# A change to a kernel

A Trainium2 kernel in raw Bass. Each change is traced through the code before it is run; then its result is given, and at the end why.

## The inputs

From the reference program:

~~~python
kernel_name = 'mk_conv_seq_d4_conv_nchw512_r2_d4b286'
~~~

The reference program's inputs, by name, type and shape:

~~~text
x: float32 [1, 256, 32, 32]
L0_conv_w_qkv: float32 [384, 256]
L0_conv_w_proj: float32 [256, 128]
L0_conv_b_proj: float32 [256]
L0_conv_pos_bias: float32 [1, 8, 16, 16]
L0_conv_gamma: float32 [256]
L0_conv_beta: float32 [256]
L1_conv_gn_gamma: float32 [256]
L1_conv_gn_beta: float32 [256]
L1_conv_wq: float32 [256, 256]
L1_conv_bq: float32 [256]
L1_conv_wk: float32 [256, 256]
L1_conv_bk: float32 [256]
L1_conv_wv: float32 [256, 256]
L1_conv_bv: float32 [256]
L1_conv_wo: float32 [256, 256]
L1_conv_bo: float32 [256]
L2_conv_gamma: float32 [256]
L2_conv_beta: float32 [256]
L2_conv_w_qkv: float32 [768, 256]
L2_conv_b_qkv: float32 [768]
L2_conv_w_proj: float32 [256, 256]
L2_conv_b_proj: float32 [256]
L3_conv_Wq: float32 [128, 256]
L3_conv_bq: float32 [128]
L3_conv_Wk: float32 [128, 256]
L3_conv_bk: float32 [128]
L3_conv_Wv: float32 [256, 256]
L3_conv_bv: float32 [256]
L3_conv_Ws: float32 [32, 256]
L3_conv_bs: float32 [32]
L3_conv_We: float32 [32, 256]
L3_conv_be: float32 [32]
~~~

## The kernel

This version passes the check below. Parts that the changes do not touch are left out, as marked.

~~~python
from contextlib import ExitStack
import concourse.bass as bass
from concourse import mybir
F32 = mybir.dt.float32
F32R = mybir.dt.float32r
ALU = mybir.AluOpType
ACT = mybir.ActivationFunctionType
AX = mybir.AxisListType
P = 128
C = 256
KC = C // P
N = 1024
HALF = 512
NH = 8
TILES = N // P
DP = 32
LEAD = (16, 12, 12)
LAG = 2
STEPS = NH * TILES
E_BUFS = 4
LAYERS = 3
HEAD_DIM = (16, 32, 32)
POS_ROWS = 4
SPLIT_ROWS = tuple(3 * d + (POS_ROWS if d == 16 else 0) for d in HEAD_DIM)
SHIFT_ROW = P - 2
RING = 3
REC_PARTS = 8
NORM_GROUP = 8
EPS_LN = 1e-5
EPS_GN = (None, 1e5, 1e-5)
L3_COLS = 128 + 128 + 256 + 32
L3_DIM = 32
RES = 16
W_COLS = (3 * 128 + C, 4 * C, 4 * C)
def attention_chain(nc, x, w0, w1, w2, w3, pos_bias, cols, row3, out):
    ctx = ExitStack()
    with ctx:
        def sb(name, shape, dt=F32):
            return ctx.enter_context(nc.sbuf_tensor(name, shape, dt))
        def sem(name):
            return ctx.enter_context(nc.semaphore(name))
        X = sb("X", [P, KC, N])
        XN = sb("XN", [P, KC, N])
# ... lines 44 to 48 left out
        q_stack = sb("q_stack", [P, NH, N], F32R)
        k_stack = sb("k_stack", [P, NH, N], F32R)
        V = sb("V", [P, TILES, NH * DP])
        E = sb("E", [P, E_BUFS, N])
        ones = sb("ones", [P, P])
        att = sb("att", [P, KC, N])
        pv_sb = sb("pv_sb", [P, 2, HALF])
        den_sb = sb("den_sb", [P, 2, HALF])
        rec_sb = sb("rec_sb", [P, HALF])
        W = [sb(f"W{l}", [P, KC, W_COLS[l]]) for l in range(LAYERS)]
        W3 = sb("W3", [P, KC, L3_COLS + L3_DIM])
        col = sb("col", [P, 40])
        max16 = sb("max16", [P, 2, 2 * TILES])
        negmax = sb("negmax", [P, 2, TILES])
        mH = sb("mH", [TILES, 2, P], F32R)
        mL = sb("mL", [TILES, 2, P], F32R)
        ident = sb("ident", [P, P])
# ... lines 66 to 75 left out
        obias = sb("obias", [P, KC])
        eps = sb("eps", [P, 3])
        posH = sb("posH", [NH, N], F32R)
        posL = sb("posL", [NH, N], F32R)
        bias3 = sb("bias3", [P, L3_COLS])
        gate = sb("gate", [P, 4, TILES])
        energy = sb("energy", [P, 3, KC, L3_DIM])
        esum = sb("esum", [P, 3, KC])
        pos_v = E[0:NH, 1, 0:HALF].rearrange("p (y x) -> p y x", x=RES)
        pos_t = E[0:NH, 1, HALF:N].rearrange("p (y x) -> p y x", x=RES)
        pos_in = E[0:NH, 3, 0:RES * RES].rearrange("p (y x) -> p y x", x=RES)
        Ke = att[0:L3_DIM, 0, :]
        attT = att[0:L3_DIM, 1, 0:C]
        pos = att[0:NH, 0, :]
        QKV3 = E[:, :, :].rearrange("p a (b n) -> p (a b) n", n=HALF)
        QS3 = V[:, :, 0:L3_DIM]
        QK3 = V[:, :, P:2 * P]
        S = ctx.enter_context(nc.psum_tensor("S", [P, 2 * RING, HALF], F32))
        B = S[:, 0:RING, :]
        A = S[:, RING:2 * RING, :]
        PV = ctx.enter_context(nc.psum_tensor("PV", [P, HALF], F32))
        M = ctx.enter_context(nc.psum_tensor("M", [P, HALF], F32))
        B_PROJ, GAM, BET = [(0, 1), (12, 13), (24, 25)], [(2, 3), (14, 15), (26, 27)], [(4, 5), (16, 17), (28, 29)]
        BQ, BK, BV = [None, (6, 7), (18, 19)], [None, (8, 9), (20, 21)], [None, (10, 11), (22, 23)]
        BE = 30
        x_in, cols_in, w_in, w_v, pos_dma, row_in, out_dma = ([sem(f"x_in{i}") for i in range(2)], sem("cols_in"),
                                                         [sem(f"w_in{l}") for l in range(4)], sem("w_v"),
                                                         sem("pos_dma"), sem("row_in"), sem("out_dma"))
        const_set, ones_set, v_ones = sem("const_set"), sem("ones_set"), sem("v_ones")
        pool_chain, dve_chain, act_chain = sem("pool_chain"), sem("dve_chain"), sem("act_chain")
# ... lines 106 to 118 left out
        out_done, x_ready = sem("out_done"), sem("x_ready")
        stats_in, stat_ready, stat_done = sem("stats_in"), sem("stat_ready"), sem("stat_done")
        sd_ready = sem("sd_ready")
        vb_done = sem("vb_done")
        ln_in, ln_done, sq_ready = sem("ln_in"), sem("ln_done"), sem("sq_ready")
        rstd_ready, ln_scaled, ln_out, eps_read = sem("rstd_ready"), sem("ln_scaled"), sem("ln_out"), sem("eps_read")
        t_done, t_used, qs_ready, en_done, gate_sums, max_ready = sem("t_done"), sem("t_used"), sem("qs_ready"), sem("en_done"), sem("gate_sums"), sem("max_ready")
        attn3, at_done, at_used, ke_done, ke_used, vo_done, fin_ready = (sem("attn3"), sem("at_done"), sem("at_used"),
            sem("ke_done"), sem("ke_used"), sem("vo_done"), sem("fin_ready"))
        UNITS = [[("q", 0, 0), ("q", 0, 1), ("k", 0, 0), ("k", 0, 1), ("v", 0, 4), ("v", 4, 4)]]
        for _ in range(2):
            UNITS.append([("q", 0, 0), ("q", 0, 1), ("k", 0, 0), ("k", 0, 1)] + [("v", t, 2) for t in (0, 2, 4, 6)]
                         + [("q", 1, 0), ("q", 1, 1), ("k", 1, 0), ("k", 1, 1)])
        UNIT0 = [sum(len(u) for u in UNITS[:l]) for l in range(LAYERS)]
        QK0 = [sum(sum(x[0] != "v" for x in u) for u in UNITS[:l]) for l in range(LAYERS)]
        def qk_index(l, n):
            return QK0[l] + sum(x[0] != "v" for x in UNITS[l][:n])
        LATE = [{}, {8: 8, 9: 9, 10: 10, 11: 11}, {8: 8, 9: 9, 10: 10, 11: 11}]
        STACK_DMAS = 6
        def stack_count(l):
            return 16 * STACK_DMAS * (l + 1)
        REC_LAYER = 3 * REC_PARTS + 3
        def rec_count(l, h):
            return l * REC_LAYER + (REC_PARTS * (h // 2 + 1) if h < 6 else 3 * REC_PARTS + (1 if h == 6 else 3))
        def score_unit(i):
            return i // (2 * TILES), i // 2 % TILES, i % 2
        ROWS_STEP = (2, 4, 4)
        p0 = SPLIT_ROWS[0] - POS_ROWS
        UNIT_ORDER = (0, 2, 1, 3)
        QUARTER = HALF // 2
        block = ctx.enter_context(nc.Block())
        def head_source(l, h):
            return (0, 16 * h) if l == 0 else (h // 4, DP * (h % 4))
        def load_stack(eng, l, h, operands="qk"):
            c, p = head_source(l, h)
            rows = HEAD_DIM[l]
            for name in operands:
                stack, parts = (q_stack, (qH, qH, qL)) if name == "q" else (k_stack, (kH, kL, kH))
                for blk, src in enumerate(parts):
                    eng.dma_start(stack[rows * blk:rows * (blk + 1), h, :].bitcast(F32),
                                  src[p:p + rows, c, :].bitcast(F32)).then_inc(stack_dma[h], 16)
        @block.sync
        def _(sp):
            sp.dma_start(W[0][:, :, 0:2 * P], w0[:, :, 0:2 * P]).then_inc(w_in[0], 16)
            for half in range(2):
                sp.dma_start(X[:, :, HALF * half:HALF * (half + 1)],
                             x[:, :, HALF * half:HALF * (half + 1)].rearrange("c p n -> p c n")).then_inc(x_in[half], 16)
            sp.dma_start(W[0][:, :, 2 * P:], w0[:, :, 2 * P:]).then_inc(w_v, 16)
            sp.dma_start(W[1][:, :, :], w1).then_inc(w_in[1], 16)
            sp.dma_start(W[2][:, :, :], w2).then_inc(w_in[2], 16)
            sp.dma_start(W3[:, :, :], w3).then_inc(w_in[3], 16)
            sp.dma_start(bias3[:, :], row3.to_broadcast([P, L3_COLS])).then_inc(row_in, 16)
            for part, src in enumerate((posH, posL)):
                sp.wait_ge(pos_ready, part + 1)
                if part == 0:
                    sp.wait_ge(stacks_clear, 3)
                for dst, r in ((q_stack, p0 + 2 + part), (k_stack, p0 + part)):
                    sp.dma_start(dst[r:r + 1, :, :].bitcast(F32), src[:, :].bitcast(F32)).then_inc(pos_rows, 16)
            def shift_rows(l, h):
                n = l * NH + h
                sp.wait_ge(rows_used, 2 * (n + 1))
                for r, src in ((0, mH), (1, mL)):
                    row = SHIFT_ROW + r
                    sp.dma_start(q_stack[row:row + 1, h, :].bitcast(F32)
                                 .rearrange("o (t c) -> o t c", t=TILES),
                                 src[:, n % 2, :].bitcast(F32)).then_inc(shift_dma[n % 2], 16)
            for l in range(LAYERS):
                if l:
                    sp.wait_ge(b_done, 2 * STEPS * l)
                for part, name in enumerate("qk"):
                    sp.wait_ge(split_ready, QK0[l] + 2 * (part + 1))
                    load_stack(sp, l, 0, name)
                load_stack(sp, l, 1)
                for h in range(NH):
                    if h + 2 == 4 and l:
                        sp.wait_ge(split_ready, QK0[l] + 8)
                    if h + 2 < NH:
                        load_stack(sp, l, h + 2)
                    shift_rows(l, h)
            for n in range(4):
                sp.wait_ge(fin_ready, n + 1)
                sp.dma_start(out[n // 2, :, HALF * (n % 2):HALF * (n % 2 + 1)],
                             XN[:, n // 2, HALF * (n % 2):HALF * (n % 2 + 1)]).then_inc(out_dma, 16)
            sp.wait_ge(out_dma, 64)
        @block.gpsimd
        def _(pool):
            pool.dma_start(pos_in[:, :, :], pos_bias[0]).then_inc(pos_dma, 16)
            pool.memset(ones[:, :], 1.0).then_inc(ones_set, 1)
            pool.memset(k_stack[:, :, :].bitcast(F32), 0.0).then_inc(stacks_clear, 1)
            pool.memset(ident[:, :], 0.0).then_inc(pool_chain, 1)
            pool.memset(group_avg[:, :], 1.0 / NORM_GROUP).then_inc(pool_chain, 1)
            pool.memset(chan_avg[:, :], 1.0 / C).then_inc(const_set, 1)
            pool.memset(gather[:, :], 0.0).then_inc(pool_chain, 1)
            pool.memset(eps[:, 0:1], EPS_LN).then_inc(const_set, 1)
            pool.memset(eps[:, 1:2], EPS_GN[1]).then_inc(const_set, 1)
            pool.memset(eps[:, 2:3], EPS_GN[2]).then_inc(const_set, 1)
            pool.wait_ge(pool_chain, 3)
            pool.affine_select(out=ident[:, :], in_=ident[:, :], compare_op=ALU.not_equal, fill=1.0, base=0,
                               pattern=[[-1, P]], channel_multiplier=1).then_inc(const_set, 1)
            for par in range(2):
                for part in range(2):
                    out_cols = gather[:, 64 * part:64 * (part + 1)].rearrange("p (g j) -> p g j", j=DP)
                    pool.affine_select(out=out_cols, in_=out_cols, compare_op=ALU.not_equal, fill=1.0,
                                       base=-64 * par - DP // 2 * part, pattern=[[-DP, 2], [part - 1, DP]],
                                       channel_multiplier=1).then_inc(pool_chain, 1)
                if par == 0:
                    pool.wait_ge(pool_chain, 5)
            pool.memset(spare[:, 0:1], 0.0).then_inc(const_set, 1)
            ga = group_avg[:, :].rearrange("p (g j) -> p g j", j=NORM_GROUP)
            pool.affine_select(out=ga, in_=ga, compare_op=ALU.is_ge, fill=0.0, base=0,
                               pattern=[[-NORM_GROUP, P // NORM_GROUP], [0, NORM_GROUP]],
                               channel_multiplier=1).then_inc(pool_chain, 1)
            pool.wait_ge(pool_chain, 8)
            pool.affine_select(out=ga, in_=ga, compare_op=ALU.is_ge, fill=0.0, base=NORM_GROUP - 1,
                               pattern=[[NORM_GROUP, P // NORM_GROUP], [0, NORM_GROUP]],
                               channel_multiplier=-1).then_inc(const_set, 1)
            pool.memset(V[:, :, :], 1.0).then_inc(v_ones, 1)
            pool.wait_ge(stacks_clear, 3)
            for dst, r in ((q_stack, p0), (k_stack, p0 + 2), (k_stack, SHIFT_ROW)):
                pool.dma_start(dst[r:r + 2, :, :].bitcast(F32), ones[:, :]).then_inc(one_rows_in, 16)
            for l in range(LAYERS):
                for unit in LATE[l].values():
                    kind, c, half = UNITS[l][unit]
                    i, cols_ = qk_index(l, unit), slice(HALF * half, HALF * (half + 1))
                    pool.wait_ge(proj_used, UNIT0[l] + unit + 1)
                    pool.wait_ge(split_ready, i)
                    pool.tensor_tensor((qL if kind == "q" else kL)[:, c, cols_], q_full[:, i % 4, :],
                                       (qH if kind == "q" else kH)[:, c, cols_].bitcast(F32),
                                       ALU.subtract).then_inc(split_ready, 1)
                for h in range(NH):
                    n = l * NH + h
                    r = 64 * (h % 2)
                    last = h == NH - 1
                    if last:
                        pool.wait_ge(rec_ready, rec_count(l, h) - 1)
                    else:
                        pool.wait_ge(rec_ready, rec_count(l, h))
                    if h == 0 and l:
                        pool.wait_ge(out_done, 4 * l)
                    wide = QUARTER if last else HALF
                    for half in range(2):
                        src = slice(r + DP * half, r + DP * half + DP)
                        pool.tensor_tensor(att[DP * (h % 4):DP * (h % 4) + DP, h // 4, HALF * half:HALF * half + wide],
                                           pv_sb[src, h // 2 % 2, 0:wide], rec_sb[src, 0:wide], ALU.mult).then_inc(att_ready, 1)
        @block.scalar
        def _(act):
# ... lines 265 to 269 left out
            def link(ins):
                chain[0] += 1
                ins.then_inc(act_chain, 1)
                act.wait_ge(act_chain, chain[0])
# ... lines 274 to 302 left out
            def probabilities(l, i):
                h, t, half = score_unit(i)
                g, v = l * STEPS + i // 2, 2 * l * STEPS + i
                if g >= E_BUFS and half == 0:
                    act.wait_ge(pv_done, g + 1 - E_BUFS)
                act.wait_ge(b_done, v + 1)
                act.activation(E[:, g % E_BUFS, HALF * half:HALF * (half + 1)], B[:, v % RING, :],
                               ACT.Exp).then_inc(e_ready, 1)
            def sums_out(h):
                act.wait_ge(pv_done, TILES * (h + 1))
                if h:
                    act.wait_ge(gathered, h)
                act.activation(sums_sb[:, :], PV[:, :], ACT.Copy).then_inc(sums_ready, 1)
            def pv_out(l, h):
                n = l * NH + h
# ... lines 318 to 329 left out
                slot = h // 2 % 2
                act.activation(den_sb[r:r + 64, slot, :], bank[64:128, :], ACT.Copy).then_inc(pv_used, 1)
                act.activation(pv_sb[r:r + 64, slot, :], bank[0:64, :], ACT.Copy).then_inc(pv_used, 1)
            for l in range(LAYERS):
                if l == 1:
                    for i, u in enumerate(UNIT_ORDER):
                        cs = slice(HALF * (u % 2), HALF * (u % 2 + 1))
                        act.wait_ge(ln_in, i + 1)
                        act.activation(XN[:, u // 2, cs], att[:, u // 2, cs], ACT.Square).then_inc(sq_ready, 1)
                    act.wait_ge(ln_done, 3)
                    act.activation(rstd8[:, 0, :], M[:, 8:8 + TILES], ACT.Sqrt, bias=eps[:, 0:1]).then_inc(sd_ready, 1)
                    for i, u in enumerate(UNIT_ORDER):
                        c, cs = u // 2, slice(HALF * (u % 2), HALF * (u % 2 + 1))
                        act.wait_ge(ln_scaled, i + 1)
                        act.activation(X[:, c, cs], X[:, c, cs], ACT.Identity, scale=col[:, GAM[0][c]:GAM[0][c] + 1],
                                       bias=col[:, BET[0][c]:BET[0][c] + 1]).then_inc(ln_out, 1)
                if l:
                    act.wait_ge(stat_done, 2 * l)
                    act.activation(gsmall[:, 4, :], M[:, 4:6], ACT.Sqrt,
                                   bias=eps[:, l:l + 1]).then_inc(sd_ready, 1)
                    act.activation(spare[:, 1:2], eps[:, 0:1], ACT.Exp).then_inc(eps_read, 1)
                    act.wait_ge(qbias_set, l)
                for n in range(len(UNITS[l])):
# ... lines 353 to 368 left out
                if l < 2:
                    if l == 0:
                        act.wait_ge(const_set, 7)
                    else:
                        act.wait_ge(eps_read, 2)
                    act.activation(spare[:, 0:1], eps[:, 0:1], ACT.Sqrt).then_inc(eps_read, 1)
            act.wait_ge(row_in, 16)
            for c in range(2):
                act.wait_ge(ke_done, c + 1)
                act.activation(Ke[:, HALF * c:HALF * (c + 1)], S[0:L3_DIM, 2 + 3 * c, :], ACT.Identity,
                               bias=col[0:L3_DIM, BE:BE + 1]).then_inc(ke_used, 1)
            act.wait_ge(gate_sums, TILES)
            act.activation(gate[:, 1, :], gate[:, 0, :], ACT.Exp, scale=-1.0 / 128).then_inc(sd_ready, 1)
            act.wait_ge(max_ready, 1)
            for c in range(KC):
                act.activation(energy[:, 0, c, :], M[:, L3_DIM * c:L3_DIM * (c + 1)], ACT.Exp,
                               bias=esum[:, 0, c:c + 1], accum_out=esum[:, 1, c:c + 1]).then_inc(sd_ready, 1)
        @block.vector
        def _(dve):
            chain = [0]
            def link(ins):
                chain[0] += 1
                ins.then_inc(dve_chain, 1)
                dve.wait_ge(dve_chain, chain[0])
            dve.memset(q_stack[:, 0:NH // 2, :].bitcast(F32), 0.0).then_inc(stacks_clear, 1)
            dve.wait_ge(pos_dma, 16)
            pv_rows = pos_v[:, :, :].rearrange("p (y two) x -> p y two x", two=2)
# ... lines 396 to 412 left out
            dve.wait_ge(pos_ready, 1)
            dve.tensor_tensor(posL[:, :], pos, posH[:, :].bitcast(F32), ALU.subtract).then_inc(pos_ready, 1)
            dve.wait_ge(cols_in, 16)
            def split(l, n):
                kind, c, half = UNITS[l][n]
                i = qk_index(l, n)
                cols_ = slice(HALF * half, HALF * (half + 1))
                dve.wait_ge(proj_used, UNIT0[l] + n + 1)
                if n not in LATE[l].values():
                    dve.tensor_copy((qH if kind == "q" else kH)[:, c, cols_], q_full[:, i % 4, :]).then_inc(high_ready, 1)
                    dve.wait_ge(high_ready, 4 * l + n + 1)
                dve.tensor_tensor((qL if kind == "q" else kL)[:, c, cols_], q_full[:, i % 4, :],
                                  (qH if kind == "q" else kH)[:, c, cols_].bitcast(F32),
                                  ALU.subtract).then_inc(split_ready, 1)
            def maxima(l, i):
                h, t, half = score_unit(i)
# ... lines 429 to 432 left out
                dve.tensor_reduce(max16[:, n % 2, half * TILES + t:half * TILES + t + 1],
                                  A[:, u % RING, :], AX.X, ALU.max, negate=True).then_inc(a_used, 1)
                if t == TILES - 1 and half == 1:
                    dve.wait_ge(a_used, u + 1)
# ... lines 437 to 440 left out
            def max_rows(l, h):
                n = l * NH + h
                dve.wait_ge(rows_done, n + 1)
                if n >= 2:
                    dve.wait_ge(shift_dma[n % 2], 32 * (n // 2))
                dve.tensor_copy(mH[:, n % 2, :], M[0:TILES, 0:P]).then_inc(rows_used, 1)
                dve.wait_ge(rows_used, 2 * n + 1)
                dve.tensor_tensor(mL[:, n % 2, :], M[0:TILES, 0:P], mH[:, n % 2, :].bitcast(F32),
                                  ALU.subtract).then_inc(rows_used, 1)
            def reciprocals(l, pair, part):
                n = l * NH + 2 * pair
                if part == 0:
                    dve.wait_ge(pv_used, 2 * (n + 2))
                    dve.wait_ge(att_ready, 2 * n)
                    if l and pair == 0:
                        dve.wait_ge(att_tail, 2 * l)
                cs = slice(HALF // REC_PARTS * part, HALF // REC_PARTS * (part + 1))
                dve.reciprocal(rec_sb[:, cs], den_sb[:, pair % 2, cs]).then_inc(rec_ready, 1)
# ... lines 459 to 496 left out
            def unit_stats(u):
                dve.bn_stats(stats[:, u // 2, u % 2, :],
                             X[:, u // 2, HALF * (u % 2):HALF * (u % 2 + 1)]).then_inc(stats_in, 1)
            for l in range(LAYERS):
# ... lines 501 to 530 left out
                for i, u in enumerate(UNIT_ORDER):
# ... lines 532 to 534 left out
                    dve.scalar_tensor_tensor(out=X[:, c, cs], in0=S[:, u, :], scalar=obias[:, c:c + 1],
                                             in1=X[:, c, cs], op0=ALU.add, op1=ALU.add).then_inc(x_ready, 1)
                    if l == 1 and i:
                        dve.wait_ge(x_ready, 4 * l + i)
                        unit_stats(UNIT_ORDER[i - 1])
                dve.wait_ge(x_ready, 4 * (l + 1))
                if l == 1:
                    unit_stats(UNIT_ORDER[3])
                if l == 0:
                    for i, u in enumerate(UNIT_ORDER):
                        c, half = u // 2, u % 2
                        cs = slice(HALF * half, HALF * (half + 1))
                        dve.wait_ge(ln_done, half + 1)
                        dve.tensor_tensor(att[:, c, cs], X[:, c, cs], S[:, 4 + half, :], ALU.subtract).then_inc(ln_in, 1)
                    dve.wait_ge(sd_ready, 1)
                    dve.reciprocal(rstd8[:, 1, :], rstd8[:, 0, :]).then_inc(rstd_ready, 1)
                    dve.wait_ge(ln_in, 4)
                    for i, u in enumerate(UNIT_ORDER):
                        c, half = u // 2, u % 2
                        cs = slice(HALF * half, HALF * (half + 1))
                        dve.wait_ge(ln_done, 4 + half)
                        dve.tensor_tensor(X[:, c, cs], att[:, c, cs], B[:, half, :], ALU.mult).then_inc(ln_scaled, 1)
                        if i >= 2:
                            dve.wait_ge(ln_out, i - 1)
                            unit_stats(UNIT_ORDER[i - 2])
                    for i in (2, 3):
                        dve.wait_ge(ln_out, i + 1)
                        unit_stats(UNIT_ORDER[i])
            dve.wait_ge(row_in, 16)
            for t in range(TILES):
                b = t % 2
                dve.wait_ge(t_done, t + 1)
                dve.tensor_tensor(QKV3[:, t, :], B[:, b, :], bias3[:, 0:HALF], ALU.add).then_inc(dve_chain, 1)
                chain[0] += 1
                dve.tensor_tensor(QS3[:, t, :], A[:, b, 0:L3_DIM], bias3[:, HALF:L3_COLS],
                                  ALU.add).then_inc(t_used, 1)
                dve.wait_ge(dve_chain, chain[0])
                link(dve.tensor_tensor(QK3[:, t, :], QKV3[:, t, 0:P], QKV3[:, t, P:2 * P], ALU.mult))
                dve.tensor_reduce(gate[:, 0, t:t + 1], QK3[:, t, :], AX.X, ALU.add).then_inc(gate_sums, 1)
            dve.wait_ge(sd_ready, 4)
            link(dve.tensor_scalar(gate[:, 2, :], gate[:, 1, :], 1.0, None, ALU.add))
            link(dve.reciprocal(gate[:, 3, :], gate[:, 2, :]))
            for t in range(TILES):
                dve.tensor_scalar(QS3[:, t, :], QS3[:, t, :], gate[:, 3, t:t + 1], None,
                                  ALU.mult).then_inc(qs_ready, 1)
            dve.wait_ge(en_done, 1)
            dve.tensor_reduce(esum[:, 0, :], M[:, 0:KC * L3_DIM].rearrange("p (c d) -> p c d", c=KC), AX.X, ALU.max,
                              negate=True).then_inc(max_ready, 1)
            dve.wait_ge(sd_ready, 6)
            link(dve.reciprocal(esum[:, 2, :], esum[:, 1, :]))
            for c in range(KC):
                dve.tensor_scalar(energy[:, 1, c, :], energy[:, 0, c, :], esum[:, 2, c:c + 1], None,
                                  ALU.mult).then_inc(attn3, 1)
            dve.wait_ge(at_done, 1)
            dve.tensor_copy(attT[:, :], M[0:L3_DIM, 0:C]).then_inc(at_used, 1)
            for u in range(4):
                c, half = u // 2, u % 2
                cs = slice(HALF * half, HALF * (half + 1))
                dve.wait_ge(vo_done, u + 1)
                dve.tensor_tensor(XN[:, c, cs], S[:, u, :], X[:, c, cs], ALU.add).then_inc(fin_ready, 1)
        @block.tensor
        def _(pe):
            def keep_warm(n):
                for _ in range(n):
                    pe.matmul(PV[:, 0:P], ones[:, :], ones[:, :], start=True, stop=True)
            def projection(l, n, chunks=range(KC)):
                kind, c, half = UNITS[l][n]
                u = UNIT0[l] + n
# ... lines 603 to 620 left out
                if KC - 1 in chunks:
                    mm.then_inc(proj_done, 1)
            def scores_for_max(l, i):
                h, t, half = score_unit(i)
                u = 2 * l * STEPS + i
                if t == 0 and half == 0:
                    pe.wait_ge(stack_dma[h], stack_count(l))
                if u >= RING:
                    pe.wait_ge(a_used, u - RING + 1)
                pe.matmul(A[:, u % RING, :], q_stack[0:SHIFT_ROW, h, P * t:P * (t + 1)],
                          k_stack[0:SHIFT_ROW, h, HALF * half:HALF * (half + 1)],
                          start=True, stop=True).then_inc(a_done, 1)
            def transpose_max(l, h):
                n = l * NH + h
                pe.wait_ge(negmax_ready, n + 1)
                if n:
                    pe.wait_ge(rows_used, 2 * n)
                if l == 0 and h >= 3:
                    pe.wait_ge(pv_used, 2 * (h - 2))
                pe.transpose(M[0:TILES, 0:P], negmax[:, n % 2, :], ident[:, :]).then_inc(rows_done, 1)
            def scores(l, i):
                h, t, half = score_unit(i)
                v = 2 * l * STEPS + i
                if t == 0 and half == 0:
                    n = l * NH + h
                    pe.wait_ge(shift_dma[n % 2], 32 * (n // 2 + 1))
                if v >= RING:
                    pe.wait_ge(e_ready, v - RING + 1)
                pe.matmul(B[:, v % RING, :], k_stack[:, h, P * t:P * (t + 1)],
                          q_stack[:, h, HALF * half:HALF * (half + 1)],
                          start=True, stop=True).then_inc(b_done, 1)
            def values(l, s):
                g, h, t = l * STEPS + s, s // TILES, s % TILES
# ... lines 654 to 676 left out
            def gather_sums(h):
                pe.wait_ge(sums_ready, h + 1)
                pe.wait_ge(rows_used, 2 * min(h + 3, NH))
                if h:
                    pe.wait_ge(pv_used, 2 * h)
                pe.matmul(M[:, :], gather[:, :], sums_sb[:, :], start=True, stop=True).then_inc(gathered, 1)
            pe.wait_ge(ones_set, 1)
            keep_warm(18)
            for l in range(LAYERS):
# ... lines 686 to 741 left out
                if l:
                    for c in range(KC):
                        for kc in range(KC):
                            mm = pe.matmul(M[:, c:c + 1], W[l][:, kc, wo + P * c:wo + P * (c + 1)],
                                           col[:, BV[l][kc]:BV[l][kc] + 1], start=(kc == 0), stop=(kc == KC - 1))
                    mm.then_inc(vb_done, 1)
                pe.wait_ge(e_ready, 2 * STEPS * (l + 1))
                pe.wait_ge(a_used, 2 * STEPS * (l + 1))
                for kc in range(KC):
# ... lines 751 to 753 left out
                    for u in UNIT_ORDER:
# ... lines 755 to 757 left out
                        if kc == KC - 1:
                            mm.then_inc(out_done, 1)
                if l == 0:
                    for half in range(2):
                        pe.wait_ge(x_ready, 2 * (half + 1))
                        for kc in range(KC):
                            mm = pe.matmul(S[:, 4 + half, :], chan_avg[:, :], X[:, kc, HALF * half:HALF * (half + 1)],
                                           start=(kc == 0), stop=(kc == KC - 1))
                        mm.then_inc(ln_done, 1)
                    for t in range(TILES):
                        if t % 4 == 0:
                            pe.wait_ge(sq_ready, 2 + 2 * (t // 4))
                        for kc in range(KC):
                            mm = pe.matmul(M[:, 8 + t:9 + t], XN[:, kc, P * t:P * (t + 1)], chan_avg[:, 0:1],
                                           start=(kc == 0), stop=(kc == KC - 1))
                    mm.then_inc(ln_done, 1)
                    pe.wait_ge(rstd_ready, 1)
                    for t in range(TILES):
                        mm = pe.matmul(B[:, t // 4, P * (t % 4):P * (t % 4 + 1)],
                                       rstd8[:, 1, t:t + 1].to_broadcast([P, P]), ident[:, :], start=True, stop=True)
                        if t % 4 == 3:
                            mm.then_inc(ln_done, 1)
            pe.wait_ge(w_in[3], 16)
            pe.wait_ge(x_ready, 4 * LAYERS)
            for c in range(2):
                for kc in range(KC):
                    mm = pe.matmul(S[0:L3_DIM, 2 + 3 * c, :], W3[:, kc, L3_COLS:L3_COLS + L3_DIM],
                                   X[:, kc, HALF * c:HALF * (c + 1)], start=(kc == 0), stop=(kc == KC - 1))
                mm.then_inc(ke_done, 1)
            for t in range(TILES):
                b = t % 2
                if t >= 2:
                    pe.wait_ge(t_used, t - 1)
                for kc in range(KC):
                    pe.matmul(B[:, b, :], X[:, kc, P * t:P * (t + 1)], W3[:, kc, 0:HALF],
                              start=(kc == 0), stop=(kc == KC - 1))
                for kc in range(KC):
                    mm = pe.matmul(A[:, b, 0:L3_DIM], X[:, kc, P * t:P * (t + 1)], W3[:, kc, HALF:L3_COLS],
                                   start=(kc == 0), stop=(kc == KC - 1))
                mm.then_inc(t_done, 1)
            for c in range(KC):
                for t in range(TILES):
                    if c == 0:
                        pe.wait_ge(qs_ready, t + 1)
                    mm = pe.matmul(M[:, L3_DIM * c:L3_DIM * (c + 1)], QKV3[:, t, 256 + P * c:256 + P * (c + 1)],
                                   QS3[:, t, :], start=(t == 0), stop=(t == TILES - 1))
            mm.then_inc(en_done, 1)
            for c in range(KC):
                pe.wait_ge(attn3, c + 1)
                mm = pe.transpose(M[0:L3_DIM, P * c:P * (c + 1)], energy[:, 1, c, :], ident[:, :])
            mm.then_inc(at_done, 1)
            pe.wait_ge(at_used, 1)
            pe.wait_ge(ke_used, 2)
            for u in range(4):
                c, half = u // 2, u % 2
                pe.matmul(S[:, u, :], attT[:, P * c:P * (c + 1)], Ke[:, HALF * half:HALF * (half + 1)],
                          start=True, stop=True).then_inc(vo_done, 1)
def kernel(**inputs):
    import numpy as np
    from concourse import bacc
    from concourse.bass_utils import run_bass_kernel_spmd
    g = {k: np.ascontiguousarray(v) for k, v in inputs.items()}
    def chunks(w):
        return np.ascontiguousarray(w.reshape(KC, P, -1).transpose(1, 0, 2))
    wp0 = np.zeros((NH, DP, C), np.float32)
    wp0[:, 0:16] = g["L0_conv_w_proj"].T.reshape(NH, 16, C)
    w0 = chunks(np.concatenate([g["L0_conv_w_qkv"].T, wp0.reshape(NH * DP, C)], 1))
    w1 = chunks(np.concatenate([g[f"L1_conv_w{n}"].T for n in "qkvo"], 1))
    w2 = chunks(np.concatenate([g["L2_conv_w_qkv"].T, g["L2_conv_w_proj"].T], 1))
    w3 = chunks(np.concatenate([g[f"L3_conv_W{n}"].T for n in "qkvse"], 1))
    vectors = [g["L0_conv_b_proj"], g["L0_conv_gamma"], g["L0_conv_beta"],
               g["L1_conv_bq"], g["L1_conv_bk"], g["L1_conv_bv"],
               g["L1_conv_bo"], g["L1_conv_gn_gamma"], g["L1_conv_gn_beta"],
               g["L2_conv_b_qkv"][0:C], g["L2_conv_b_qkv"][C:2 * C], g["L2_conv_b_qkv"][2 * C:],
               g["L2_conv_b_proj"], g["L2_conv_gamma"], g["L2_conv_beta"]]
    cols = np.zeros((P, 40), np.float32)
    for i, v in enumerate(vectors):
        cols[:, 2 * i:2 * i + 2] = v.reshape(KC, P).T
    cols[0:L3_DIM, 30] = g["L3_conv_be"]
    row3 = np.concatenate([g[f"L3_conv_b{n}"] for n in "qkvs"])[None, :]
    arrays = {"x_in_dram": g["x"].reshape(KC, P, N), "w0_dram": w0, "w1_dram": w1, "w2_dram": w2, "w3_dram": w3,
              "pos_dram": g["L0_conv_pos_bias"], "cols_dram": cols, "row3_dram": row3}
    nc = bacc.Bacc("TRN2", target_bir_lowering=False, num_devices=1)
    args = [nc.dram_tensor(n, a.shape, mybir.dt.from_np(a.dtype), kind="ExternalInput").ap() for n, a in arrays.items()]
    out = nc.dram_tensor("out_dram", (KC, P, N), F32, kind="ExternalOutput").ap()
    attention_chain(nc, *args, out)
    r = run_bass_kernel_spmd(nc, [arrays], core_ids=[0])
    return r.results[0]["out_dram"].reshape(1, C, 32, 32)
~~~

## The check

Each version is built for the chip and then run in the instruction-level simulator with its race detector on. The run must end, and the outputs must be finite and agree with the reference within bounds. A version can fail by a data race, a semaphore race, a deadlock, NaN or inf, wrong values, a read of memory that it has not written, or a refusal by the build. The simulator fills memory that was never written with NaN and refuses most reads of bytes that still belong to an earlier tile.

## Change 1, to the kernel above

~~~diff
--- before.py
+++ after.py
@@ -28,8 +28,10 @@
 NORM_GROUP = 8
 EPS_LN = 1e-5
 EPS_GN = (None, 1e5, 1e-5)
-L3_COLS = 128 + 128 + 256 + 32
 L3_DIM = 32
+L3_QKS = 128 + 128 + L3_DIM
+L3_COLS = L3_QKS + C
+L3_STACK = 3 * L3_DIM
 RES = 16
 W_COLS = (3 * 128 + C, 4 * C, 4 * C)
 def attention_chain(nc, x, w0, w1, w2, w3, pos_bias, cols, row3, out):
@@ -56,7 +58,7 @@
         den_sb = sb("den_sb", [P, 2, HALF])
         rec_sb = sb("rec_sb", [P, HALF])
         W = [sb(f"W{l}", [P, KC, W_COLS[l]]) for l in range(LAYERS)]
-        W3 = sb("W3", [P, KC, L3_COLS + L3_DIM])
+        W3 = sb("W3", [P, KC, L3_COLS + L3_STACK])
         col = sb("col", [P, 40])
         max16 = sb("max16", [P, 2, 2 * TILES])
         negmax = sb("negmax", [P, 2, TILES])
@@ -79,17 +81,23 @@
         posL = sb("posL", [NH, N], F32R)
         bias3 = sb("bias3", [P, L3_COLS])
         gate = sb("gate", [P, 4, TILES])
-        energy = sb("energy", [P, 3, KC, L3_DIM])
+        energy = sb("energy", [P, KC, L3_DIM])
+        fold = sb("fold", [P, L3_DIM])
+        G_sb = sb("G_sb", [P, 3 * L3_DIM])
         esum = sb("esum", [P, 3, KC])
         pos_v = E[0:NH, 1, 0:HALF].rearrange("p (y x) -> p y x", x=RES)
         pos_t = E[0:NH, 1, HALF:N].rearrange("p (y x) -> p y x", x=RES)
         pos_in = E[0:NH, 3, 0:RES * RES].rearrange("p (y x) -> p y x", x=RES)
-        Ke = att[0:L3_DIM, 0, :]
-        attT = att[0:L3_DIM, 1, 0:C]
         pos = att[0:NH, 0, :]
-        QKV3 = E[:, :, :].rearrange("p a (b n) -> p (a b) n", n=HALF)
-        QS3 = V[:, :, 0:L3_DIM]
-        QK3 = V[:, :, P:2 * P]
+        XT = E[:, :, :].rearrange("p a n -> p (a n)")[:, 0:TILES * (C + 1)].rearrange("p (t c) -> p t c", t=TILES)
+        QK = V
+        QK_prod = pv_sb[:, :, :].rearrange("p a (t d) -> p (a t) d", d=P)
+        QS = att[:, 0, 0:TILES * L3_DIM].rearrange("p (t d) -> p t d", t=TILES)
+        Ke = att[L3_DIM:2 * L3_DIM, 1, :]
+        G_parts = den_sb[:, 0, 0:C + 1]
+        soft = rec_sb[:, 0:KC * L3_STACK].rearrange("p (c r d) -> p c r d", c=KC, r=3)
+        ke_stack = q_stack[0:L3_STACK, 0, :]
+        at_stack = q_stack[0:L3_STACK, 1, 0:C]
         S = ctx.enter_context(nc.psum_tensor("S", [P, 2 * RING, HALF], F32))
         B = S[:, 0:RING, :]
         A = S[:, RING:2 * RING, :]
@@ -122,9 +130,13 @@
         vb_done = sem("vb_done")
         ln_in, ln_done, sq_ready = sem("ln_in"), sem("ln_done"), sem("sq_ready")
         rstd_ready, ln_scaled, ln_out, eps_read = sem("rstd_ready"), sem("ln_scaled"), sem("ln_out"), sem("eps_read")
-        t_done, t_used, qs_ready, en_done, gate_sums, max_ready = sem("t_done"), sem("t_used"), sem("qs_ready"), sem("en_done"), sem("gate_sums"), sem("max_ready")
-        attn3, at_done, at_used, ke_done, ke_used, vo_done, fin_ready = (sem("attn3"), sem("at_done"), sem("at_used"),
-            sem("ke_done"), sem("ke_used"), sem("vo_done"), sem("fin_ready"))
+        t_done, t_used, xt_done, xt_used = sem("t_done"), sem("t_used"), sem("xt_done"), sem("xt_used")
+        gate_sums, gate_exp, qs_ready, fold_set = sem("gate_sums"), sem("gate_exp"), sem("qs_ready"), sem("fold_set")
+        parts_done, parts_used, G_done, G_used = sem("parts_done"), sem("parts_used"), sem("G_done"), sem("G_used")
+        en_done, max_ready, en_exp, soft_ready = sem("en_done"), sem("max_ready"), sem("en_exp"), sem("soft_ready")
+        at_done, at_ready, ke_done, ke_used, ke_ready = (sem("at_done"), sem("at_ready"), sem("ke_done"), sem("ke_used"),
+                                                         sem("ke_ready"))
+        vo_done, fin_dve, fin_act = sem("vo_done"), sem("fin_dve"), sem("fin_act")
         UNITS = [[("q", 0, 0), ("q", 0, 1), ("k", 0, 0), ("k", 0, 1), ("v", 0, 4), ("v", 4, 4)]]
         for _ in range(2):
             UNITS.append([("q", 0, 0), ("q", 0, 1), ("k", 0, 0), ("k", 0, 1)] + [("v", t, 2) for t in (0, 2, 4, 6)]
@@ -133,7 +145,7 @@
         QK0 = [sum(sum(x[0] != "v" for x in u) for u in UNITS[:l]) for l in range(LAYERS)]
         def qk_index(l, n):
             return QK0[l] + sum(x[0] != "v" for x in UNITS[l][:n])
-        LATE = [{}, {8: 8, 9: 9, 10: 10, 11: 11}, {8: 8, 9: 9, 10: 10, 11: 11}]
+        LATE = [{}, {2: 8, 5: 9, 8: 10, 10: 11}, {2: 8, 5: 9, 8: 10, 10: 11}]
         STACK_DMAS = 6
         def stack_count(l):
             return 16 * STACK_DMAS * (l + 1)
@@ -144,6 +156,9 @@
             return i // (2 * TILES), i // 2 % TILES, i % 2
         ROWS_STEP = (2, 4, 4)
         p0 = SPLIT_ROWS[0] - POS_ROWS
+        QKS_BANK, XT_BANK = (0, 2), (4, 5)
+        KE_BANK = (1, 3)
+        FINAL = (0, 2, 4, 5)
         UNIT_ORDER = (0, 2, 1, 3)
         QUARTER = HALF // 2
         block = ctx.enter_context(nc.Block())
@@ -196,7 +211,7 @@
                         load_stack(sp, l, h + 2)
                     shift_rows(l, h)
             for n in range(4):
-                sp.wait_ge(fin_ready, n + 1)
+                sp.wait_ge(fin_act if n % 2 else fin_dve, n // 2 + 1)
                 sp.dma_start(out[n // 2, :, HALF * (n % 2):HALF * (n % 2 + 1)],
                              XN[:, n // 2, HALF * (n % 2):HALF * (n % 2 + 1)]).then_inc(out_dma, 16)
             sp.wait_ge(out_dma, 64)
@@ -372,17 +387,28 @@
                     else:
                         act.wait_ge(eps_read, 2)
                     act.activation(spare[:, 0:1], eps[:, 0:1], ACT.Sqrt).then_inc(eps_read, 1)
-            act.wait_ge(row_in, 16)
-            for c in range(2):
-                act.wait_ge(ke_done, c + 1)
-                act.activation(Ke[:, HALF * c:HALF * (c + 1)], S[0:L3_DIM, 2 + 3 * c, :], ACT.Identity,
-                               bias=col[0:L3_DIM, BE:BE + 1]).then_inc(ke_used, 1)
+            act.activation(XT[:, :, C:C + 1], ones[:, 0:TILES].rearrange("p (t o) -> p t o", o=1), ACT.Copy).then_inc(xt_used, 1)
+            for t in range(TILES):
+                act.wait_ge(xt_done, t + 1)
+                act.activation(XT[:, t, 0:C], S[:, XT_BANK[t % 2], 0:C], ACT.Copy).then_inc(xt_used, 1)
             act.wait_ge(gate_sums, TILES)
-            act.activation(gate[:, 1, :], gate[:, 0, :], ACT.Exp, scale=-1.0 / 128).then_inc(sd_ready, 1)
+            act.activation(gate[:, 1, :], gate[:, 0, :], ACT.Exp, scale=-1.0 / 128).then_inc(gate_exp, 1)
+            def key_out(half):
+                cs = slice(HALF * half, HALF * (half + 1))
+                act.wait_ge(ke_done, half + 1)
+                act.activation(Ke[:, cs], S[L3_DIM:2 * L3_DIM, KE_BANK[half], :], ACT.Identity,
+                               bias=col[L3_DIM:2 * L3_DIM, BE:BE + 1]).then_inc(ke_used, 1)
+                act.activation(ke_stack[:, cs], S[0:L3_STACK, KE_BANK[half], :], ACT.Identity,
+                               bias=col[0:L3_STACK, BE:BE + 1]).then_inc(ke_used, 1)
+            key_out(0)
+            key_out(1)
             act.wait_ge(max_ready, 1)
             for c in range(KC):
-                act.activation(energy[:, 0, c, :], M[:, L3_DIM * c:L3_DIM * (c + 1)], ACT.Exp,
-                               bias=esum[:, 0, c:c + 1], accum_out=esum[:, 1, c:c + 1]).then_inc(sd_ready, 1)
+                act.activation(energy[:, c, :], M[:, P + L3_DIM * c:P + L3_DIM * (c + 1)], ACT.Exp,
+                               bias=esum[:, 0, c:c + 1], accum_out=esum[:, 1, c:c + 1]).then_inc(en_exp, 1)
+            for u in (1, 3):
+                act.wait_ge(vo_done, u + 1)
+                act.activation(XN[:, u // 2, HALF:N], S[:, FINAL[u], :], ACT.Copy).then_inc(fin_act, 1)
         @block.vector
         def _(dve):
             chain = [0]
@@ -561,37 +587,53 @@
                         dve.wait_ge(ln_out, i + 1)
                         unit_stats(UNIT_ORDER[i])
             dve.wait_ge(row_in, 16)
+            dve.tensor_reduce(fold[:, :], ident[:, :].rearrange("p (g d) -> p d g", d=L3_DIM), AX.X, ALU.add).then_inc(fold_set, 1)
             for t in range(TILES):
                 b = t % 2
                 dve.wait_ge(t_done, t + 1)
-                dve.tensor_tensor(QKV3[:, t, :], B[:, b, :], bias3[:, 0:HALF], ALU.add).then_inc(dve_chain, 1)
+                dve.tensor_tensor(QK[:, t, :], S[:, QKS_BANK[b], 0:2 * P], bias3[:, 0:2 * P], ALU.add).then_inc(dve_chain, 1)
                 chain[0] += 1
-                dve.tensor_tensor(QS3[:, t, :], A[:, b, 0:L3_DIM], bias3[:, HALF:L3_COLS],
+                dve.tensor_tensor(QS[:, t, :], S[:, QKS_BANK[b], 2 * P:L3_QKS], bias3[:, 2 * P:L3_QKS],
                                   ALU.add).then_inc(t_used, 1)
                 dve.wait_ge(dve_chain, chain[0])
-                link(dve.tensor_tensor(QK3[:, t, :], QKV3[:, t, 0:P], QKV3[:, t, P:2 * P], ALU.mult))
-                dve.tensor_reduce(gate[:, 0, t:t + 1], QK3[:, t, :], AX.X, ALU.add).then_inc(gate_sums, 1)
-            dve.wait_ge(sd_ready, 4)
+                link(dve.tensor_tensor(QK_prod[:, t, :], QK[:, t, 0:P], QK[:, t, P:2 * P], ALU.mult))
+                dve.tensor_reduce(gate[:, 0, t:t + 1], QK_prod[:, t, :], AX.X, ALU.add).then_inc(gate_sums, 1)
+            dve.wait_ge(gate_exp, 1)
             link(dve.tensor_scalar(gate[:, 2, :], gate[:, 1, :], 1.0, None, ALU.add))
             link(dve.reciprocal(gate[:, 3, :], gate[:, 2, :]))
-            for t in range(TILES):
-                dve.tensor_scalar(QS3[:, t, :], QS3[:, t, :], gate[:, 3, t:t + 1], None,
-                                  ALU.mult).then_inc(qs_ready, 1)
+            dve.wait_ge(t_used, TILES)
+            dve.tensor_tensor(QS, QS, gate[:, 3, :].rearrange("p (t o) -> p t o", o=1).to_broadcast([P, TILES, L3_DIM]),
+                              ALU.mult).then_inc(qs_ready, 1)
+            dve.wait_ge(parts_done, 1)
+            dve.tensor_copy(G_parts, PV[:, 0:C + 1]).then_inc(parts_used, 1)
+            def key_low(half):
+                cs = slice(HALF * half, HALF * (half + 1))
+                mid = slice(L3_DIM, 2 * L3_DIM)
+                dve.wait_ge(ke_used, 2 * (half + 1))
+                dve.tensor_tensor(ke_stack[mid, cs], Ke[:, cs], ke_stack[mid, cs].bitcast(F32),
+                                  ALU.subtract).then_inc(ke_ready, 1)
+            dve.wait_ge(G_done, 1)
+            dve.tensor_copy(G_sb[:, 0:2 * L3_DIM], M[:, 0:2 * L3_DIM]).then_inc(G_used, 1)
+            dve.tensor_copy(G_sb[0:1, 2 * L3_DIM:], M[0:1, 2 * L3_DIM:3 * L3_DIM]).then_inc(G_used, 1)
             dve.wait_ge(en_done, 1)
-            dve.tensor_reduce(esum[:, 0, :], M[:, 0:KC * L3_DIM].rearrange("p (c d) -> p c d", c=KC), AX.X, ALU.max,
+            dve.tensor_reduce(esum[:, 0, :], M[:, P:P + KC * L3_DIM].rearrange("p (c d) -> p c d", c=KC), AX.X, ALU.max,
                               negate=True).then_inc(max_ready, 1)
-            dve.wait_ge(sd_ready, 6)
+            key_low(0)
+            dve.wait_ge(en_exp, 2)
             link(dve.reciprocal(esum[:, 2, :], esum[:, 1, :]))
             for c in range(KC):
-                dve.tensor_scalar(energy[:, 1, c, :], energy[:, 0, c, :], esum[:, 2, c:c + 1], None,
-                                  ALU.mult).then_inc(attn3, 1)
+                dve.tensor_scalar(soft[:, c, :, :], energy[:, c:c + 1, :].to_broadcast([P, 3, L3_DIM]), esum[:, 2, c:c + 1],
+                                  None, ALU.mult).then_inc(soft_ready, 1)
+            key_low(1)
             dve.wait_ge(at_done, 1)
-            dve.tensor_copy(attT[:, :], M[0:L3_DIM, 0:C]).then_inc(at_used, 1)
-            for u in range(4):
-                c, half = u // 2, u % 2
-                cs = slice(HALF * half, HALF * (half + 1))
+            dve.tensor_copy(at_stack, M[0:L3_STACK, C:2 * C]).then_inc(at_ready, 1)
+            dve.wait_ge(at_ready, 1)
+            low = slice(2 * L3_DIM, L3_STACK)
+            dve.tensor_tensor(at_stack[low, :], M[low, C:2 * C], at_stack[low, :].bitcast(F32),
+                              ALU.subtract).then_inc(at_ready, 1)
+            for u in (0, 2):
                 dve.wait_ge(vo_done, u + 1)
-                dve.tensor_tensor(XN[:, c, cs], S[:, u, :], X[:, c, cs], ALU.add).then_inc(fin_ready, 1)
+                dve.tensor_copy(XN[:, u // 2, 0:HALF], S[:, FINAL[u], :]).then_inc(fin_dve, 1)
         @block.tensor
         def _(pe):
             def keep_warm(n):
@@ -777,41 +819,71 @@
                                        rstd8[:, 1, t:t + 1].to_broadcast([P, P]), ident[:, :], start=True, stop=True)
                         if t % 4 == 3:
                             mm.then_inc(ln_done, 1)
+            def keys(half, kc):
+                mm = pe.matmul(S[0:L3_STACK, KE_BANK[half], :], W3[:, kc, L3_COLS:L3_COLS + L3_STACK],
+                               X[:, kc, HALF * half:HALF * (half + 1)], start=(kc == 0), stop=(kc == KC - 1))
+                if kc == KC - 1:
+                    mm.then_inc(ke_done, 1)
+            def residual(u):
+                pe.matmul(S[:, FINAL[u], :], ident[:, :], X[:, u // 2, HALF * (u % 2):HALF * (u % 2 + 1)],
+                          start=True, stop=False)
             pe.wait_ge(w_in[3], 16)
-            pe.wait_ge(x_ready, 4 * LAYERS)
-            for c in range(2):
-                for kc in range(KC):
-                    mm = pe.matmul(S[0:L3_DIM, 2 + 3 * c, :], W3[:, kc, L3_COLS:L3_COLS + L3_DIM],
-                                   X[:, kc, HALF * c:HALF * (c + 1)], start=(kc == 0), stop=(kc == KC - 1))
-                mm.then_inc(ke_done, 1)
             for t in range(TILES):
                 b = t % 2
+                if t % 4 == 0:
+                    pe.wait_ge(x_ready, 4 * LAYERS - (2 if t == 0 else 0))
                 if t >= 2:
                     pe.wait_ge(t_used, t - 1)
                 for kc in range(KC):
-                    pe.matmul(B[:, b, :], X[:, kc, P * t:P * (t + 1)], W3[:, kc, 0:HALF],
-                              start=(kc == 0), stop=(kc == KC - 1))
-                for kc in range(KC):
-                    mm = pe.matmul(A[:, b, 0:L3_DIM], X[:, kc, P * t:P * (t + 1)], W3[:, kc, HALF:L3_COLS],
+                    mm = pe.matmul(S[:, QKS_BANK[b], 0:L3_QKS], X[:, kc, P * t:P * (t + 1)], W3[:, kc, 0:L3_QKS],
                                    start=(kc == 0), stop=(kc == KC - 1))
                 mm.then_inc(t_done, 1)
+                if t >= 2:
+                    pe.wait_ge(xt_used, t)
+                for kc in range(KC):
+                    mm = pe.transpose(S[:, XT_BANK[b], P * kc:P * (kc + 1)], X[:, kc, P * t:P * (t + 1)], ident[:, :])
+                mm.then_inc(xt_done, 1)
+            for kc in range(KC):
+                keys(0, kc)
+            pe.wait_ge(qs_ready, 1)
+            pe.wait_ge(xt_used, TILES + 1)
+            for t in range(TILES):
+                r = L3_DIM * (t % 4)
+                mm = pe.matmul(PV[r:r + L3_DIM, 0:C + 1], QS[:, t, :], XT[:, t, :], start=(t < 4), stop=(t >= 4))
+            mm.then_inc(parts_done, 1)
+            keys(1, 0)
+            pe.wait_ge(parts_used, 1)
+            pe.wait_ge(fold_set, 1)
+            for kc in range(KC):
+                pe.matmul(M[:, L3_DIM * kc:L3_DIM * (kc + 1)], G_parts[:, P * kc:P * (kc + 1)], fold[:, :],
+                          start=True, stop=True)
+            pe.matmul(M[0:1, 2 * L3_DIM:3 * L3_DIM], G_parts[:, C:C + 1], fold[:, :],
+                      start=True, stop=True).then_inc(G_done, 1)
+            keys(1, 1)
+            pe.wait_ge(G_used, 2)
             for c in range(KC):
-                for t in range(TILES):
-                    if c == 0:
-                        pe.wait_ge(qs_ready, t + 1)
-                    mm = pe.matmul(M[:, L3_DIM * c:L3_DIM * (c + 1)], QKV3[:, t, 256 + P * c:256 + P * (c + 1)],
-                                   QS3[:, t, :], start=(t == 0), stop=(t == TILES - 1))
+                out_cols = M[:, P + L3_DIM * c:P + L3_DIM * (c + 1)]
+                for kc in range(KC):
+                    pe.matmul(out_cols, W3[:, kc, L3_QKS + P * c:L3_QKS + P * (c + 1)],
+                              G_sb[:, L3_DIM * kc:L3_DIM * (kc + 1)], start=(kc == 0), stop=False)
+                mm = pe.matmul(out_cols, bias3[0:1, L3_QKS + P * c:L3_QKS + P * (c + 1)], G_sb[0:1, 2 * L3_DIM:],
+                               start=False, stop=True)
             mm.then_inc(en_done, 1)
+            pe.wait_ge(t_used, TILES)
+            for u in range(2):
+                residual(u)
+            pe.wait_ge(soft_ready, KC)
             for c in range(KC):
-                pe.wait_ge(attn3, c + 1)
-                mm = pe.transpose(M[0:L3_DIM, P * c:P * (c + 1)], energy[:, 1, c, :], ident[:, :])
+                mm = pe.transpose(M[0:L3_STACK, C + P * c:C + P * (c + 1)], soft[:, c, :, :].rearrange("p r d -> p (r d)"), ident[:, :])
             mm.then_inc(at_done, 1)
-            pe.wait_ge(at_used, 1)
-            pe.wait_ge(ke_used, 2)
+            for u in range(2, 4):
+                residual(u)
+            pe.wait_ge(at_ready, 2)
+            pe.wait_ge(ke_ready, 2)
             for u in range(4):
                 c, half = u // 2, u % 2
-                pe.matmul(S[:, u, :], attT[:, P * c:P * (c + 1)], Ke[:, HALF * half:HALF * (half + 1)],
-                          start=True, stop=True).then_inc(vo_done, 1)
+                pe.matmul(S[:, FINAL[u], :], at_stack[:, P * c:P * (c + 1)], ke_stack[:, HALF * half:HALF * (half + 1)],
+                          start=False, stop=True).then_inc(vo_done, 1)
 def kernel(**inputs):
     import numpy as np
     from concourse import bacc
@@ -824,7 +896,7 @@
     w0 = chunks(np.concatenate([g["L0_conv_w_qkv"].T, wp0.reshape(NH * DP, C)], 1))
     w1 = chunks(np.concatenate([g[f"L1_conv_w{n}"].T for n in "qkvo"], 1))
     w2 = chunks(np.concatenate([g["L2_conv_w_qkv"].T, g["L2_conv_w_proj"].T], 1))
-    w3 = chunks(np.concatenate([g[f"L3_conv_W{n}"].T for n in "qkvse"], 1))
+    w3 = chunks(np.concatenate([g[f"L3_conv_W{n}"].T for n in "qksveee"], 1))
     vectors = [g["L0_conv_b_proj"], g["L0_conv_gamma"], g["L0_conv_beta"],
                g["L1_conv_bq"], g["L1_conv_bk"], g["L1_conv_bv"],
                g["L1_conv_bo"], g["L1_conv_gn_gamma"], g["L1_conv_gn_beta"],
@@ -833,8 +905,8 @@
     cols = np.zeros((P, 40), np.float32)
     for i, v in enumerate(vectors):
         cols[:, 2 * i:2 * i + 2] = v.reshape(KC, P).T
-    cols[0:L3_DIM, 30] = g["L3_conv_be"]
-    row3 = np.concatenate([g[f"L3_conv_b{n}"] for n in "qkvs"])[None, :]
+    cols[0:L3_STACK, 30] = np.tile(g["L3_conv_be"], 3)
+    row3 = np.concatenate([g[f"L3_conv_b{n}"] for n in "qksv"])[None, :]
     arrays = {"x_in_dram": g["x"].reshape(KC, P, N), "w0_dram": w0, "w1_dram": w1, "w2_dram": w2, "w3_dram": w3,
               "pos_dram": g["L0_conv_pos_bias"], "cols_dram": cols, "row3_dram": row3}
     nc = bacc.Bacc("TRN2", target_bir_lowering=False, num_devices=1)
~~~

### Trace

1. The hunks, in order.
   - Constants: `L3_QKS` = 128+128+32 = 288, `L3_COLS` = 544, `L3_STACK` = 96.
   - `W3` grows from 576 to 640 columns per chunk. `energy` shrinks; `fold` and `G_sb` are new.
   - Views: `XT` on `E`, `QK` on `V`, `QK_prod` on `pv_sb`, `QS` and `Ke` on `att`, `G_parts` on `den_sb`, `soft` on `rec_sb`, `ke_stack` and `at_stack` on `q_stack` heads 0 and 1.
   - Semaphores of the last layer are replaced. `LATE` keys go from 8..11 to 2, 5, 8, 10.
   - Banks: `QKS_BANK` (0,2), `XT_BANK` (4,5), `KE_BANK` (1,3), `FINAL` (0,2,4,5).
   - SP waits on `fin_act` or `fin_dve`. The ACT, DVE and PE tails of layer 3 are rewritten. Host packing becomes "qksveee", "qksv" and a tiled `be`.

2. Shapes and packing. Widths q 128, k 128, s 32, v 256, then e three times 32 give 640 = `L3_COLS + L3_STACK`. V weights start at 288 = `L3_QKS`, as the energy matmul reads them. `row3` has 544 values, as `bias3` does. Growth per partition: W3 +512, energy -512, fold +128, G_sb +384, so 512 bytes net. The total cannot be formed because declarations are left out. `XT` needs 8*257 = 2056 of 4096 elements; `QK_prod` is 8 times 128 = 1024 elements; `soft` is 192 of 512.

3. Algebra. Old energy was V^T QS with V = X^T Wv + bv. The new code forms QS^T [X^T | 1] in `PV`, four partition groups with t%4. `fold[p, d]` sums `ident` over g, so it is 1 where p%32 == d. `G_parts^T @ fold` adds the four groups, giving X QS in `M` columns 0:64 and the sum of QS in row 0, columns 64:96. Energy adds Wv^T G over two chunks and `bias3[0:1]` times that row. The operands of the K=1 product both start at partition 0. This equals the old expression.

4. Does the early wait let PE touch live data? At t=0 `pe.wait_ge(x_ready, 4 * LAYERS - 2)` is 10. With `UNIT_ORDER = (0, 2, 1, 3)` the ninth and tenth increments are u=0 and u=2: `X` half 0 of both chunks, and banks 0 and 2 have been read. Tiles 0..3 read columns 0:512 only, and QKS writes banks 0 and 2. At t=4 the wait is 12. Banks 4 and 5 were last read by the maxima, and PE waits for all of `a_used` before the layer's output projection. Banks 1 and 3 are written only by `keys`, after the wait for 12.

5. Transposed X counts. ACT first raises `xt_used` to 1 with the ones column, then to t+2 after tile t. PE at t=2 waits 2 (tile 0 copied), at t=7 waits 7 (tile 5 copied), and the final wait is 9. Bank t%2 is therefore free each time. QKS: `t_used` ≥ t-1 at t=2 means tile 0 was read; the QK add sits ahead of the QS add on DVE, whose queue is strict FIFO by the Trainium skill's TensorE page.

6. Could the ones column overwrite `E` while PE still reads it? ACT writes `XT[:, :, C:C+1]` with no new wait. The last printed ACT work of layer 2 includes `pv_out`, which copies a finished `bank` into `den_sb` and `pv_sb`; that result exists only after the last value matmul has read `E`. Its wait is in left-out lines (pv_out, last_heads partly left out), so this rests on the copy needing a complete result. `ones` is written by Pool before `ones_set`, which PE awaits before any result ACT consumes. The column stays 1.0: the tile copies write only 0:C.

7. Reused SBUF views. `V`, `att` and `q_stack` were read by PE matmuls preceding `t_done` or `ke_done`; MATMULs complete in order on PE. `pv_sb` and `rec_sb` were read by the Pool multiply that feeds the output projection, thus before `x_ready` 12. The DMA rows of `q_stack` heads 0 and 1 were awaited through `stack_dma`, and the shift rows are 126 and 127, outside 0:96. `Ke` in `att` chunk 1 and `QS` in chunk 0 do not overlap.

8. PSUM accumulation. In `PV`, `start=(t < 4)` hits partitions 0, 32, 64, 96 once each and t=4..7 accumulate. The PSUM page of the Trainium skill gives the zero region as bank times written quadrant, so the four open groups do not clear each other. Width 257 fits 512. `M` closes each group before the next start, and clearing bits leaves data. `keys(1, 0)` opens bank 3 and `keys(1, 1)` closes it with only `PV` and `M` untouched by it in between. `residual` opens banks 0, 2 then 4, 5; the transposes between go to `M`, so the final `start=False` matmul adds X once.

9. Bank ownership. `residual(0)` and `residual(1)` come after `t_used` 8; `residual(2)` and `residual(3)` after `xt_used` 9. The G writes in `M` are read before `G_used` 2, which precedes the energies. DVE reads the maxima, then `max_ready` lets ACT read. PE writes `M` again only after `soft_ready` 2, which follows `en_exp` 2. DVE and ACT never hold `M` together. Final reads take a different bank from the one PE writes next.

10. Split products. `ke_stack` rows become high, low, high: ACT writes all 96, then DVE writes 32:64 as `Ke` minus high. `at_stack` rows become high, high, low through 64:96. The product is AhKh + AhKl + AlKh. `Ke` and `ke_stack[mid]` both start at partition 32, avoiding the quadrant hazard. The low step of `at_stack` waits `at_ready` 1. `col` is filled for 96 rows. `ke_stack` and `at_stack`, written for PE, carry F32R; residual operands are F32 on both sides.

11. Cycle test. PE stops at `qs_ready`; DVE needs `gate_exp`; ACT needs `gate_sums` 8 after its copies, all already fed. PE then stops at `parts_used`, then `G_used`. ACT sits in `key_out(1)` until `keys(1, 1)`, which needs only `G_done`'s predecessors. ACT then takes `max_ready`. DVE's `key_low(0)` needs `ke_used` 2, `key_low(1)` needs 4. PE's last waits, `at_ready` 2 and `ke_ready` 2, are met. SP waits 1, 1, 2, 2, matching two increments per semaphore.

12. Removed waits. ACT no longer waits `row_in`, and touches nothing it guarded. PE reads `bias3` after `t_used` from DVE, which waited for `row_in`. `sd_ready` totals 3 in the printed earlier layers and nobody awaits 4 now. In-place `QS` waits `t_used` 8, and gate row 3 is linked.

13. `LATE`. The values stay 8, 9, 10, 11 in that order, so Pool's loop, the DVE exclusion and `qk_index` are unchanged. The keys are consumed in left-out loop code, and the bank taken by late projections is in projection (partly left out). The printed consumers show order and counts preserved; no conflict follows from a printed line.

14. Weighing. No fault was established. The riskiest new access is the unguarded ones write into `E`, closed as far as visible by ACT's earlier copy of the finished bank; next is the earlier placement of late projections, whose bank is unseen. The starts at partition 96 and the mixed F32 and F32R accumulation have consistent operands within each instruction. The forecast is a pass.

Verdict before the run: it passes the check (chance of passing: 74 in 100).

### Result

The version passed the check.

## Why change 1 passed

A near version failed with a data race:

~~~text
PsumBankConflict: PSUM bank conflict (core 0): DVE READ(S) and the earlier PE WRITE(S) both use PSUM bank 1, partitions 0-31, and nothing orders them: the earlier instruction is PE instruction #1674 and engine DVE is only synchronized with PE instructions through #1667.
Prior Instruction I-5876 :  PE Matmult out=[dt.float32@S_set+512:[[3072, 128], [1, 288]]] in=[dt.float32@W3_set+640:[[1280, 128], [1, 288]], dt.float32@X_set+1152:[[2048, 128], [1, 128]]] start_tensor_calc=False stop_tensor_calc=True tile_size=(128, 128) tile_position=(0, 0)  update:S[t_done]++1
[cut]
~~~

From that version to this one (the hunks that bear on the fault; 4 others are left out):

~~~diff
--- before.py
+++ after.py
@@ -157,5 +157,7 @@
         ROWS_STEP = (2, 4, 4)
         p0 = SPLIT_ROWS[0] - POS_ROWS
-        FINAL = (0, 1, 3, 4)
+        QKS_BANK, XT_BANK = (0, 2), (4, 5)
+        KE_BANK = (1, 3)
+        FINAL = (0, 2, 4, 5)
         UNIT_ORDER = (0, 2, 1, 3)
         QUARTER = HALF // 2
@@ -834,5 +836,5 @@
                     pe.wait_ge(t_used, t - 1)
                 for kc in range(KC):
-                    mm = pe.matmul(B[:, b, 0:L3_QKS], X[:, kc, P * t:P * (t + 1)], W3[:, kc, 0:L3_QKS],
+                    mm = pe.matmul(S[:, QKS_BANK[b], 0:L3_QKS], X[:, kc, P * t:P * (t + 1)], W3[:, kc, 0:L3_QKS],
                                    start=(kc == 0), stop=(kc == KC - 1))
                 mm.then_inc(t_done, 1)
@@ -840,5 +842,5 @@
                     pe.wait_ge(xt_used, t)
                 for kc in range(KC):
-                    mm = pe.transpose(A[:, b, P * kc:P * (kc + 1)], X[:, kc, P * t:P * (t + 1)], ident[:, :])
+                    mm = pe.transpose(S[:, XT_BANK[b], P * kc:P * (kc + 1)], X[:, kc, P * t:P * (t + 1)], ident[:, :])
                 mm.then_inc(xt_done, 1)
             for kc in range(KC):
~~~

PE starts layer 3 before DVE has finished layer 2's residual adds. At t=0 it waits for `x_ready` 10, and only at t=4 for 12. With `UNIT_ORDER = (0, 2, 1, 3)`, 10 covers the DVE reads of `S[:, u, :]` for u=0 and u=2, so banks 0 and 2 are free while 1 and 3 may still be read. `QKS_BANK, XT_BANK = (0, 2), (4, 5)` keeps tiles 0 to 3 inside banks 0, 2, 4 and 5; `KE_BANK = (1, 3)` is written only by `keys`, after the wait for 12.

The near version wrote `B[:, b, 0:L3_QKS]`, banks 0 and 1. The message names the PE write at `S_set+512` with `X_set+1152`: bank 1, kc=1, t=1. The DVE read is cut off; it is likely the residual add of u=1, since the QKS adds wait on `t_done`. The near version's transposes into `A[:, b, ...]` also put tile 0 in bank 3, u=3's bank; this is inferred from the code, since the message names only bank 1. The rule, that two engines may not use one bank and quadrant unordered, comes from the message and the PSUM page; the counts come from the code.

On a chip. No chip run of this version is shown, and a pass in the simulator leaves that open.

The trace in hindsight. The forecast was right. Step 4 decided it: count 10 frees banks 0 and 2, and 12 precedes any write to 1 and 3. Step 8 is false where it says "with only `PV` and `M` untouched by it in between": the `PV` matmuls come before `keys(1, 0)`, and only the `M` matmuls stand between it and `keys(1, 1)`. Step 7 says `pv_sb` and `rec_sb` were read "by the Pool multiply"; for the last head that covers only `wide = QUARTER` columns per half, and the rest is in left-out lines. Steps 6 and 13 also rested on left-out lines; the pass settles both for the simulator. Step 14 ranked the `E` write first, while the bank order of step 4 was the place a near version broke.

To carry over. When a wait is lowered so that PE starts before all readers of earlier PSUM banks finish, list which banks the lower count frees in the readers' own order, and check every bank written before the full wait against that list.
